# A change to a kernel

A Trainium2 kernel in Tile for eight cores. Each change is traced through the code before it is run; then its result is given, and at the end why.

## The inputs

From the reference program:

~~~python
kernel_name = 'mk_audio_tower_d1_tok_audfeat768_r4_da238d'
~~~

The reference program's inputs, by name, type and shape, before any split over the cores:

~~~text
x: bfloat16 [64, 256, 192]
L0_tok_W_w: bfloat16 [192, 192]
L0_tok_W_b: bfloat16 [192]
L0_tok_b: bfloat16 [192]
L0_tok_V_w: bfloat16 [1, 192]
L0_tok_V_b: bfloat16 [1]
L0_tok_P_w: bfloat16 [192, 192]
L0_tok_P_b: bfloat16 [192]
L0_attn_basis_w: bfloat16 [64, 192]
L0_attn_core: bfloat16 [64, 64]
L0_attn_head_residual: bfloat16 [12, 64, 64]
L0_attn_value_w: bfloat16 [192, 192]
L0_attn_value_b: bfloat16 [192]
L0_ffn_gate_weight: bfloat16 [8, 192]
L0_ffn_gate_bias: bfloat16 [8]
L0_ffn_w1: bfloat16 [8, 128, 192]
L0_ffn_w2: bfloat16 [8, 192, 128]
L0_ffn_w3: bfloat16 [8, 128, 192]
L0_ffn_sw1: bfloat16 [128, 192]
L0_ffn_sw2: bfloat16 [192, 128]
L0_ffn_sw3: bfloat16 [128, 192]
~~~

## The kernel

This version passes the check below.

~~~python
import concourse.bass as bass
import concourse.tile as tile
from concourse import mybir
from concourse.libnrt import (
    PhysicalAddress,
    get_dma_mask_from_physical,
    logical_to_physical_core_id,
)
F32 = mybir.dt.float32
BF = mybir.dt.bfloat16
FH = mybir.dt.float16
AF = mybir.ActivationFunctionType
OP = mybir.AluOpType
AX = mybir.AxisListType
NB = 8
P = 127
D = 192
NH = 12
E = 9
EPS = 1e-5
def input_shard_spec():
    return {"x": (("core_a", "core_b", "hbm"), None, None)}
def _gather_route(arm):
    me = arm.logical % 8
    dst = logical_to_physical_core_id(arm.logical - me, arm.node_id_4, trn_type="TRN2")
    src = logical_to_physical_core_id(arm.logical, arm.node_id_4, trn_type="TRN2")
    pa = PhysicalAddress.from_phys(dst)
    return me, pa.rid, pa.pnc, get_dma_mask_from_physical(src, dst)
def kernel(tc, ins, outs):
    nc = tc.nc
    out = outs[0][:]
    ins = {k: v[:] for k, v in ins.items()}
    with (
        tc.tile_pool(name="const", bufs=1) as cp,
        tc.tile_pool(name="work", bufs=2) as wp,
        tc.tile_pool(name="small", bufs=3) as sp,
        tc.tile_pool(name="psb", bufs=3, space=bass.MemoryType.PSUM) as pb,
        tc.tile_pool(name="pss", bufs=2, space=bass.MemoryType.PSUM) as ps,
    ):
        _body(tc, nc, ins, out, cp, wp, sp, pb, ps)
def _body(tc, nc, ins, out, cp, wp, sp, pb, ps):
    V, S, G, T, SY = nc.vector, nc.scalar, nc.gpsimd, nc.tensor, nc.sync
    def big(dtype=F32):
        if dtype == BF:
            return pb.tile([128, 2, 1024], BF, name="big", tag="big")
        return pb.tile([128, 2, 512], F32, name="big", tag="big")
    def small(dtype=F32):
        if dtype != F32:
            return ps.tile([128, 1024], dtype, name="sml", tag="sml")
        return ps.tile([128, 512], F32, name="sml", tag="sml")
    x = ins["x"]
    xt = cp.tile([128, NB, 2, D], BF, name="xt")
    xs = cp.tile([128, NB, 2, D], BF, name="xs")
    W1 = cp.tile([128, 320], BF, name="W1")
    W2 = cp.tile([64, 320], BF, name="W2")
    Ww = ins["L0_tok_W_w"]
    for q in range(4):
        b0 = q * 2
        SY.dma_start(out=xt[:, b0:b0 + 2], in_=x[b0:b0 + 2].rearrange("b (j l) f -> j b l f", l=2))
    S.dma_start(out=W1[:, 0:192], in_=Ww[0:128, :])
    S.dma_start(out=W1[:, 192:256], in_=Ww[0:128, 128:192])
    S.dma_start(out=W2[:, 0:192], in_=Ww[128:192, :])
    S.dma_start(out=W2[:, 192:256], in_=Ww[128:192, 128:192])
    bW = cp.tile([128, 2], BF, name="bW")
    bb = cp.tile([128, 2], BF, name="bb")
    for t_, src in ((bW, ins["L0_tok_W_b"]), (bb, ins["L0_tok_b"])):
        G.dma_start(out=t_[:, 0:1], in_=src[0:128].unsqueeze(1))
        for l in range(2):
            G.dma_start(out=t_[64 * l:64 * l + 64, 1:2], in_=src[128:192].unsqueeze(1))
    Vc = cp.tile([128, 3], BF, name="Vc")
    V.memset(Vc[:], 0.0)
    vw = ins["L0_tok_V_w"]
    G.dma_start(out=Vc[:, 0:1], in_=vw[0, 0:128].unsqueeze(1))
    for l in range(2):
        G.dma_start(out=Vc[64 * l:64 * l + 64, 1 + l:2 + l], in_=vw[0, 128:192].unsqueeze(1))
    vb_bc = cp.tile([128, 1], BF, name="vbb")
    G.dma_start(out=vb_bc[:], in_=ins["L0_tok_V_b"].partition_broadcast(128))
    ident = cp.tile([128, 128], BF, name="ident")
    G.memset(ident[:], 0.0)
    G.affine_select(out=ident[:], in_=ident[:], compare_op=OP.not_equal, fill=1.0, base=0,
                    pattern=[[-1, 128]], channel_multiplier=1)
    idh = cp.tile([128, 128], FH, name="idh")
    G.tensor_copy(out=idh[:], in_=ident[:])
    for h in range(2):
        b0 = 4 * h
        SY.dma_start(out=xs[0:P, b0:b0 + 4],
                     in_=x[b0:b0 + 4, 2:256, :].rearrange("b (j l) f -> j b l f", l=2))
    Paug = cp.tile([96, 2, 193], BF, name="Paug")
    SY.dma_start(out=Paug[:, :, 0:192], in_=ins["L0_tok_P_w"].rearrange("(c p) f -> p c f", p=96))
    SY.dma_start(out=Paug[:, :, 192:193], in_=ins["L0_tok_P_b"].rearrange("(c p one) -> p c one", p=96, one=1))
    bas = cp.tile([64, D], BF, name="bas")
    SY.dma_start(out=bas[:], in_=ins["L0_attn_basis_w"][:, :])
    val = cp.tile([96, 2, D], BF, name="val")
    SY.dma_start(out=val[:], in_=ins["L0_attn_value_w"].rearrange("(c p) f -> p c f", p=96))
    core = cp.tile([64, 64], BF, name="core")
    SY.dma_start(out=core[:], in_=ins["L0_attn_core"][:, :])
    hr = cp.tile([64, NH, 64], BF, name="hr")
    SY.dma_start(out=hr[:], in_=ins["L0_attn_head_residual"].rearrange("h r s -> r h s"))
    vbias = cp.tile([128, D], BF, name="vbias")
    SY.dma_start(out=vbias[:], in_=ins["L0_attn_value_b"].partition_broadcast(128))
    gw = cp.tile([8, D], BF, name="gw")
    SY.dma_start(out=gw[:], in_=ins["L0_ffn_gate_weight"][:, :])
    gbias = cp.tile([128, 8], BF, name="gbias")
    SY.dma_start(out=gbias[:], in_=ins["L0_ffn_gate_bias"].partition_broadcast(128))
    w13 = cp.tile([128, E, 2, D], BF, name="w13")
    SY.dma_start(out=w13[:, 0:8, 0, :], in_=ins["L0_ffn_w1"].rearrange("e i d -> i e d"))
    SY.dma_start(out=w13[:, 0:8, 1, :], in_=ins["L0_ffn_w3"].rearrange("e i d -> i e d"))
    SY.dma_start(out=w13[:, 8, 0, :], in_=ins["L0_ffn_sw1"][:, :])
    SY.dma_start(out=w13[:, 8, 1, :], in_=ins["L0_ffn_sw3"][:, :])
    w2n = cp.tile([96, E, 2, 128], BF, name="w2n")
    for c in range(2):
        SY.dma_start(out=w2n[:, 0:8, c, :], in_=ins["L0_ffn_w2"][:, 96 * c:96 * c + 96, :].rearrange("e p i -> p e i"))
        SY.dma_start(out=w2n[:, 8, c, :], in_=ins["L0_ffn_sw2"][96 * c:96 * c + 96, :])
    WA = cp.tile([128, 3, 128], BF, name="WA")
    WB = cp.tile([128, 2, 128], BF, name="WB")
    BD = cp.tile([128, 128], BF, name="BD")
    V.memset(WA[:, 1:3, :], 0.0)
    V.memset(WB[:], 0.0)
    V.memset(BD[:], 0.0)
    biasT = cp.tile([128, 2], F32, name="biasT")
    V.tensor_tensor(out=biasT[:], in0=bW[:], in1=bb[:], op=OP.add)
    pw = small(BF)
    T.transpose(pw[:, 0:128], W1[:, 0:128], ident[:])
    T.transpose(pw[:, 128:192], W2[:, 0:128], ident[0:64, 0:64])
    T.transpose(pw[:, 192:320], W1[:, 128:256], ident[:])
    T.transpose(pw[:, 320:384], W2[:, 128:256], ident[0:64, 0:64])
    V.tensor_copy(out=WA[:, 0, :], in_=pw[:, 0:128])
    V.tensor_copy(out=WA[:, 1, 0:64], in_=pw[:, 128:192])
    V.tensor_copy(out=WA[:, 2, 64:128], in_=pw[:, 128:192])
    for l in range(2):
        r = slice(64 * l, 64 * l + 64)
        V.tensor_copy(out=WB[r, l, :], in_=pw[r, 192:320])
        V.tensor_copy(out=BD[r, 64 * l:64 * l + 64], in_=pw[r, 320:384])
    xT1 = cp.tile([128, 2, 2, 512], BF, name="xT1")
    xT2 = cp.tile([128, 2, 512], BF, name="xT2")
    A1 = cp.tile([128, 2, 2, 512], BF, name="A1")
    A2 = cp.tile([128, 2, 512], BF, name="A2")
    w = cp.tile([128, NB, 4], F32, name="w")
    B = cp.tile([128, NB, 4, P], FH, name="B")
    attT = cp.tile([128, 2, NB * P], FH, name="attT")
    V.memset(attT[96:97, :, :], 1.0)
    def tok_a(h):
        t1 = big(BF)
        for q in range(4):
            for l in range(2):
                T.transpose(t1[:, 0, l * 512 + q * 128:l * 512 + q * 128 + 128], xt[:, 4 * h + q, l, 0:128], ident[:])
        V.tensor_copy(out=xT1[:, h].rearrange("p l n -> p (l n)"), in_=t1[:, 0, :])
        xc = wp.tile([128, 4, 2, 64], BF, name="xc")
        V.tensor_copy(out=xc[:], in_=xt[:, 4 * h:4 * h + 4, :, 128:192])
        for q in range(4):
            T.transpose(t1[:, 1, q * 128:q * 128 + 128], xc[:, q].rearrange("p l f -> p (l f)"), ident[:])
        S.copy(out=xT2[:, h, :], in_=t1[:, 1, 0:512])
    def tok_b(h):
        a = big()
        for l in range(2):
            T.matmul(a[:, l, :], lhsT=WA[:, 0, :], rhs=xT1[:, h, l, :], start=True, stop=False)
            T.matmul(a[:, l, :], lhsT=WB[:, l, :], rhs=xT2[:, h, :], start=False, stop=True)
        S.activation(out=A1[:, h], in_=a[:], func=AF.Tanh, bias=biasT[:, 0:1])
        a2 = small()
        T.matmul(a2[:], lhsT=WA[:, 1, :], rhs=xT1[:, h, 0, :], start=True, stop=False)
        T.matmul(a2[:], lhsT=WA[:, 2, :], rhs=xT1[:, h, 1, :], start=False, stop=False)
        T.matmul(a2[:], lhsT=BD[:], rhs=xT2[:, h, :], start=False, stop=True)
        S.activation(out=A2[:, h], in_=a2[:], func=AF.Tanh, bias=biasT[:, 1:2])
    def tok_c(h):
        sc = small()
        for q in range(4):
            for s in range(2):
                c0 = q * 4 + 2 * s
                n0 = q * 128 + s
                T.matmul(sc[0:P, c0:c0 + 2], lhsT=A2[:, h, n0:n0 + P], rhs=Vc[:, 1:3], start=True, stop=False, skip_group_check=True)
                for l in range(2):
                    T.matmul(sc[0:P, c0 + l:c0 + l + 1], lhsT=A1[:, h, l, n0:n0 + P], rhs=Vc[:, 0:1], start=False, stop=True, skip_group_check=True)
        s4 = sp.tile([128, 4, 4], F32, name="s4")
        V.tensor_scalar(out=s4[0:P].rearrange("p a b -> p (a b)"), in0=sc[0:P, 0:16], scalar1=vb_bc[0:P], scalar2=None, op0=OP.add)
        mx = sp.tile([128, 4], F32, name="mx4")
        V.tensor_reduce(out=mx[0:P], in_=s4[0:P], axis=AX.X, op=OP.max)
        V.tensor_tensor(out=s4[0:P], in0=s4[0:P], in1=mx[0:P].unsqueeze(2).to_broadcast([P, 4, 4]), op=OP.subtract)
        e4 = sp.tile([128, 4, 4], F32, name="e4")
        S.activation(out=e4[0:P], in_=s4[0:P], func=AF.Exp)
        z4 = sp.tile([128, 4], F32, name="z4")
        V.tensor_reduce(out=z4[0:P], in_=e4[0:P], axis=AX.X, op=OP.add)
        r4 = sp.tile([128, 4], F32, name="r4")
        V.reciprocal(out=r4[0:P], in_=z4[0:P])
        V.tensor_tensor(out=w[0:P, 4 * h:4 * h + 4, :], in0=e4[0:P], in1=r4[0:P].unsqueeze(2).to_broadcast([P, 4, 4]), op=OP.mult)
        for q in range(4):
            b = 4 * h + q
            G.affine_select(out=B[0:P, b], in_=w[0:P, b, :].unsqueeze(2).to_broadcast([P, 4, P]),
                            compare_op=OP.is_equal, fill=0.0, base=0, pattern=[[0, 4], [-1, P]], channel_multiplier=1)
    def tok_d(h):
        at = big()
        for q in range(4):
            b = 4 * h + q
            for c in range(2):
                for k in range(4):
                    src = (xt if k < 2 else xs)[0:P, b, k % 2, 96 * c:96 * c + 96]
                    T.matmul(at[0:96, c, q * P:q * P + P], lhsT=src, rhs=B[0:P, b, k, :], start=(k == 0), stop=(k == 3))
        V.tensor_copy(out=attT[0:96, 0, h * 508:h * 508 + 508], in_=at[0:96, 0, 0:508])
        S.copy(out=attT[0:96, 1, h * 508:h * 508 + 508], in_=at[0:96, 1, 0:508])
    R = cp.tile([96, 2, 512], FH, name="R")
    Wall = cp.tile([128, 2, 512], FH, name="Wall")
    Mh = cp.tile([128, NH, 64], BF, name="Mh")
    basc = cp.tile([64, D], FH, name="basc")
    valc = cp.tile([96, 2, D], FH, name="valc")
    def prep_proj():
        G.memset(Mh[64:128], 0.0)
        bm = sp.tile([64, 1], F32, name="bm")
        V.tensor_reduce(out=bm[:], in_=bas[:], axis=AX.X, op=OP.add)
        V.tensor_scalar(out=bm[:], in0=bm[:], scalar1=1.0 / D, scalar2=None, op0=OP.mult)
        V.tensor_scalar(out=basc[:], in0=bas[:], scalar1=bm[:], scalar2=None, op0=OP.subtract)
        vm = sp.tile([96, 2], F32, name="vm")
        V.tensor_reduce(out=vm[:], in_=val[:], axis=AX.X, op=OP.add)
        V.tensor_scalar(out=vm[:], in0=vm[:], scalar1=1.0 / D, scalar2=None, op0=OP.mult)
        for c in range(2):
            V.tensor_scalar(out=valc[:, c, :], in0=val[:, c, :], scalar1=vm[:, c:c + 1], scalar2=None, op0=OP.subtract)
        rp = small(FH)
        for c in range(2):
            o = c * 256
            T.transpose(rp[0:96, o:o + 64], basc[:, 96 * c:96 * c + 96], idh[0:64, 0:64])
            for c2 in range(2):
                T.transpose(rp[0:96, o + 64 + 96 * c2:o + 160 + 96 * c2], valc[:, c2, 96 * c:96 * c + 96], idh[0:96, 0:96])
        G.memset(R[:, :, 0:192], 0.0)
        rv = rp[0:96, 0:512].rearrange("p (c n) -> p c n", c=2)
        V.tensor_copy(out=R[:, :, 192:256], in_=rv[:, :, 0:64])
        V.tensor_copy(out=R[:, :, 256:512], in_=rv[:, :, 0:256])
        for c in range(2):
            G.tensor_copy(out=R[:, c, 96 * c:96 * c + 96], in_=ident[0:96, 0:96])
        wp_ = big()
        for c in range(2):
            m = 96 if c == 0 else 97
            for k in range(2):
                T.matmul(wp_[0:m, c, :], lhsT=Paug[:, k, 96 * c:96 * c + m], rhs=R[:, k, :], start=(k == 0), stop=(k == 1))
        V.tensor_copy(out=Wall[0:96, 0, :], in_=wp_[0:96, 0, :])
        V.tensor_copy(out=Wall[0:97, 1, :], in_=wp_[0:97, 1, :])
        hs = sp.tile([64, 64], F32, name="hs")
        V.tensor_reduce(out=hs[:], in_=hr[:].rearrange("p h s -> p s h"), axis=AX.X, op=OP.add)
        cm = sp.tile([64, 64], F32, name="cm")
        V.tensor_tensor(out=cm[:], in0=core[:], in1=hs[:], op=OP.subtract)
        V.tensor_scalar(out=cm[:], in0=cm[:], scalar1=1.0 / (8 * NH), scalar2=None, op0=OP.mult)
        V.scalar_tensor_tensor(out=Mh[0:64], in0=hr[:], scalar=0.125, in1=cm[:].unsqueeze(1).to_broadcast([64, NH, 64]),
                               op0=OP.mult, op1=OP.add)
    hsb = cp.tile([128, NB, D], F32, name="hsb")
    vaug = cp.tile([128, NB, NH, 17], BF, name="vaug")
    G.memset(vaug[:], 1.0)
    latd = cp.tile([128, NB, 128], BF, name="latd")
    latEO = cp.tile([128, 2, NB * P], BF, name="latEO")
    G.memset(latEO[:], 0.0)
    Qs = cp.tile([128, 6, NB * P], BF, name="Qs")
    mhalf = cp.tile([128, 1], F32, name="mhalf")
    G.memset(mhalf[:], -0.5)
    def rstd_of(st, n):
        mv = sp.tile([128, 2], F32, name="mv")
        V.bn_aggr(out=mv[0:P], in_=st[0:P])
        rs = sp.tile([128, 1], F32, name="rs")
        ve = sp.tile([128, 1], F32, name="ve")
        V.tensor_scalar(out=ve[0:P], in0=mv[0:P, 1:2], scalar1=EPS, scalar2=None, op0=OP.add)
        G.tensor_tensor(out=rs[0:P], in0=ve[0:P], in1=mhalf[0:P], op=OP.pow)
        return mv, rs
    def proj(h):
        for q in range(4):
            b = 4 * h + q
            pj = small()
            T.matmul(pj[0:P, :], lhsT=attT[0:96, 0, b * P:b * P + P], rhs=Wall[0:96, 0, :], start=True, stop=False)
            T.matmul(pj[0:P, :], lhsT=attT[0:97, 1, b * P:b * P + P], rhs=Wall[0:97, 1, :], start=False, stop=True)
            st = sp.tile([128, 6], F32, name="st")
            V.bn_stats(out=st[0:P], in_=pj[0:P, 0:192])
            mv, rs = rstd_of(st, P)
            S.copy(out=hsb[0:P, b, :], in_=pj[0:P, 0:192])
            S.activation(out=latd[0:P, b, :], in_=pj[0:P, 192:320], func=AF.Copy, scale=rs[0:P])
            V.scalar_tensor_tensor(out=vaug[0:P, b, :, 0:16], in0=pj[0:P, 320:512].rearrange("p (h e) -> p h e", h=NH),
                                   scalar=rs[0:P], in1=vbias[0:P].rearrange("p (h e) -> p h e", h=NH), op0=OP.mult, op1=OP.add)
        lt = small(BF)
        for q in range(4):
            T.transpose(lt[:, q * 128:q * 128 + P], latd[0:P, 4 * h + q, :], ident[0:P, 0:P])
        hh = slice(h * 508, h * 508 + 508)
        lv = lt[:, 0:512].rearrange("p (q n) -> p q n", q=4)[:, :, 0:P]
        V.tensor_copy(out=latEO[0:64, 0, hh].rearrange("p (q n) -> p q n", q=4), in_=lv[0:64])
        V.tensor_copy(out=latEO[64:128, 1, hh].rearrange("p (q n) -> p q n", q=4), in_=lv[64:128])
        for pr in range(0, 6, 2):
            qp = big()
            for u in range(2):
                T.matmul(qp[:, u, 0:508], lhsT=Mh[:, 2 * (pr + u):2 * (pr + u) + 2, :], rhs=latEO[:, 0, hh], start=True, stop=True)
            if pr == 2:
                S.copy(out=Qs[:, pr:pr + 2, hh], in_=qp[:, :, 0:508])
            else:
                V.tensor_copy(out=Qs[:, pr:pr + 2, hh], in_=qp[:, :, 0:508])
    h2 = cp.tile([128, NB, D], F32, name="h2")
    xn2 = cp.tile([128, NB, D], FH, name="xn2")
    def attn(b):
        bs = slice(b * P, b * P + P)
        cx = small()
        for g in range(2):
            sT = big()
            for par in range(2):
                T.matmul(sT[0:P, par, 0:381], lhsT=latEO[:, par, bs], rhs=Qs[:, 3 * g:3 * g + 3, bs], start=True, stop=True)
            ex = wp.tile([128, 2, 381], BF, name="ex", bufs=4)
            S.activation(out=ex[0:P], in_=sT[0:P, :, 0:381], func=AF.Exp)
            for u in range(3):
                for par in range(2):
                    hd = 2 * (3 * g + u) + par
                    T.matmul(cx[0:P, hd * 17:hd * 17 + 17], lhsT=ex[0:P, par, u * P:u * P + P], rhs=vaug[0:P, b, hd, :],
                             start=True, stop=True, skip_group_check=True)
        cv = cx[0:P, 0:204].rearrange("p (h e) -> p h e", h=NH)
        rz = sp.tile([128, NH], F32, name="rz")
        V.reciprocal(out=rz[0:P], in_=cv[:, :, 16])
        cn = sp.tile([128, NH, 16], F32, name="cn")
        V.tensor_tensor(out=cn[0:P], in0=cv[:, :, 0:16], in1=rz[0:P].unsqueeze(2).to_broadcast([P, NH, 16]), op=OP.mult)
        G.tensor_tensor(out=h2[0:P, b, :], in0=cn[0:P].rearrange("p h e -> p (h e)"), in1=hsb[0:P, b, :], op=OP.add)
        st = sp.tile([128, 6], F32, name="st")
        V.bn_stats(out=st[0:P], in_=h2[0:P, b, :])
        mv, rs = rstd_of(st, P)
        V.tensor_scalar(out=xn2[0:P, b, :], in0=h2[0:P, b, :], scalar1=mv[0:P, 0:1], scalar2=rs[0:P], op0=OP.subtract, op1=OP.mult)
    w13T = cp.tile([96, E, 2, 2, 128], BF, name="w13T")
    w2T = cp.tile([128, E, D], BF, name="w2T")
    gT = cp.tile([96, 2, 8], BF, name="gT")
    def prep_ffn():
        pg = small(BF)
        for c in range(2):
            T.transpose(pg[0:96, 8 * c:8 * c + 8], gw[:, 96 * c:96 * c + 96], ident[0:8, 0:8])
        V.tensor_copy(out=gT[:], in_=pg[0:96, 0:16].rearrange("p (c e) -> p c e", c=2))
        for e in range(E):
            pt = small(BF)
            for wh in range(2):
                for c in range(2):
                    o = (wh * 2 + c) * 128
                    T.transpose(pt[0:96, o:o + 128], w13[:, e, wh, 96 * c:96 * c + 96], ident[:])
            pt2 = pt[:, 512:704]
            for c in range(2):
                T.transpose(pt2[:, 96 * c:96 * c + 96], w2n[:, e, c, :], ident[0:96, 0:96])
            src = pt[0:96, 0:512].rearrange("p (a n) -> p a n", a=4)
            dst = w13T[:, e].rearrange("p a b n -> p (a b) n")
            if e % 2:
                S.copy(out=dst, in_=src)
                S.copy(out=w2T[:, e, :], in_=pt2)
            else:
                V.tensor_copy(out=dst, in_=src)
                V.tensor_copy(out=w2T[:, e, :], in_=pt2)
    selb = cp.tile([128, 8], F32, name="selb")
    tie = cp.tile([128, 8], F32, name="tie")
    def prep_gate():
        for e in range(8):
            G.memset(tie[:, e:e + 1], -2e-7 * e)
        G.tensor_tensor(out=selb[:], in0=gbias[:], in1=tie[:], op=OP.add)
    cwT_d = nc.dram_tensor("cwT_d", [2, 32, P], BF)
    recv = cp.tile([128, 8, NB, D], BF, name="recv")
    osb = cp.tile([128, NB, D], BF, name="osb")
    cwb = cp.tile([128, 2, 4, 8, P], BF, name="cwb")
    def ffn_norm(h):
        xp = small(FH)
        for c in range(2):
            for q in range(4):
                T.transpose(xp[0:96, c * 512 + q * 128:c * 512 + q * 128 + P], xn2[0:P, 4 * h + q, 96 * c:96 * c + 96], idh[0:P, 0:P])
        xnT = wp.tile([96, 2, 508], FH, name="xnT")
        V.tensor_copy(out=xnT[:].rearrange("p c (q n) -> p c q n", q=4),
                      in_=xp[0:96, :].rearrange("p (c q n) -> p c q n", c=2, q=4)[:, :, :, 0:P])
        lg = small()
        for q in range(4):
            for c in range(2):
                T.matmul(lg[0:P, 8 * q:8 * q + 8], lhsT=xnT[:, c, q * P:q * P + P], rhs=gT[:, c, :], start=(c == 0), stop=(c == 1))
        th = sp.tile([128, 32], F32, name="th")
        S.activation(out=th[0:P], in_=lg[0:P, 0:32], func=AF.Tanh, scale=0.5)
        sg = sp.tile([128, 4, 8], F32, name="sg")
        V.tensor_scalar(out=sg[0:P].rearrange("p a b -> p (a b)"), in0=th[0:P], scalar1=0.5, scalar2=0.5, op0=OP.mult, op1=OP.add)
        sv = sp.tile([128, 4, 8], F32, name="sv")
        V.tensor_tensor(out=sv[0:P], in0=sg[0:P], in1=selb[0:P].unsqueeze(1).to_broadcast([P, 4, 8]), op=OP.add)
        gs = sp.tile([128, 4, 8], F32, name="gs")
        V.memset(gs[0:P, :, 4:8], -1e30)
        svp = sv[0:P].rearrange("p a (g k) -> p a g k", k=2)
        V.tensor_tensor(out=gs[0:P, :, 0:4], in0=svp[:, :, :, 0], in1=svp[:, :, :, 1], op=OP.add)
        m8 = sp.tile([128, 4, 8], F32, name="m8")
        for q in range(4):
            V.max(out=m8[0:P, q, :], in_=gs[0:P, q, :])
        gm = sp.tile([128, 4, 4], F32, name="gm")
        V.tensor_tensor(out=gm[0:P], in0=gs[0:P, :, 0:4], in1=m8[0:P, :, 1:2].to_broadcast([P, 4, 4]), op=OP.is_lt)
        ms = sp.tile([128, 4, 8], F32, name="ms")
        V.scalar_tensor_tensor(out=ms[0:P].rearrange("p a (g k) -> p (a g) k", k=2),
                               in0=gm[0:P].rearrange("p a g -> p (a g)").unsqueeze(2).to_broadcast([P, 16, 2]),
                               scalar=-1e30, in1=sv[0:P].rearrange("p a (g k) -> p (a g) k", k=2), op0=OP.mult, op1=OP.add)
        m9 = sp.tile([128, 4, 8], F32, name="m9")
        for q in range(4):
            V.max(out=m9[0:P, q, :], in_=ms[0:P, q, :])
        sel = sp.tile([128, 4, 8], F32, name="sel")
        V.tensor_tensor(out=sel[0:P], in0=ms[0:P], in1=m9[0:P, :, 1:2].to_broadcast([P, 4, 8]), op=OP.is_ge)
        V.tensor_tensor(out=sel[0:P], in0=sel[0:P], in1=sg[0:P], op=OP.mult)
        sm = sp.tile([128, 4], F32, name="sm")
        V.tensor_reduce(out=sm[0:P], in_=sel[0:P], axis=AX.X, op=OP.add)
        V.tensor_scalar(out=sm[0:P], in0=sm[0:P], scalar1=1e-6, scalar2=None, op0=OP.add)
        rc = sp.tile([128, 4], F32, name="rc")
        V.reciprocal(out=rc[0:P], in_=sm[0:P])
        cw = sp.tile([128, 4, 8], BF, name="cw")
        V.tensor_tensor(out=cw[0:P], in0=sel[0:P], in1=rc[0:P].unsqueeze(2).to_broadcast([P, 4, 8]), op=OP.mult)
        ct = small(BF)
        T.transpose(ct[0:32, 0:P], cw[0:P].rearrange("p a b -> p (a b)"), ident[0:P, 0:P])
        cs = sp.tile([32, P], BF, name="cs")
        V.tensor_copy(out=cs[:], in_=ct[0:32, 0:P])
        SY.dma_start(out=cwT_d[h], in_=cs[:])
        SY.dma_start(out=cwb[:, h].rearrange("p a e n -> p (a e n)"),
                     in_=cwT_d[h].rearrange("a n -> (a n)").partition_broadcast(128))
        return xnT
    def ffn(h, xnT):
        gg = wp.tile([128, E, 508], BF, name="gg")
        for e in [8, 0, 1, 2, 3, 4, 5, 6, 7]:
            hp = big()
            for wh in range(2):
                for c in range(2):
                    T.matmul(hp[:, wh, 0:508], lhsT=w13T[:, e, wh, c, :], rhs=xnT[:, c, :], start=(c == 0), stop=(c == 1))
            sl = wp.tile([128, 508], BF, name="sl", bufs=3)
            S.activation(out=sl[:], in_=hp[:, 0, 0:508], func=AF.Silu)
            V.tensor_tensor(out=gg[:, e, :], in0=hp[:, 1, 0:508], in1=sl[:], op=OP.mult)
            if e < 8:
                V.tensor_tensor(out=gg[:, e, :].rearrange("p (a n) -> p a n", a=4), in0=gg[:, e, :].rearrange("p (a n) -> p a n", a=4),
                                in1=cwb[:, h, :, e, :], op=OP.mult)
        for q2 in range(2):
            y = small()
            for u in range(2):
                q = 2 * q2 + u
                for i, e in enumerate([8, 0, 1, 2, 3, 4, 5, 6, 7]):
                    T.matmul(y[0:P, u * D:u * D + D], lhsT=gg[:, e, q * P:q * P + P], rhs=w2T[:, e, :], start=(i == 0), stop=(i == 8))
            b0 = 4 * h + 2 * q2
            V.tensor_tensor(out=osb[0:P, b0:b0 + 2].rearrange("p a d -> p (a d)"), in0=y[0:P, 0:2 * D],
                            in1=h2[0:P, b0:b0 + 2].rearrange("p a d -> p (a d)"), op=OP.add)
    ov = out.rearrange("(r b) p d -> r p b d", b=NB)
    def send(cc, hlf):
        hb = slice(4 * hlf, 4 * hlf + 4)
        for arm in tc.SwitchCoreId([mybir.EngineType.Pool], n=256):
            me, rid, pnc, mask = _gather_route(arm)
            if me == 0:
                n = 0
                for r in range(1, 8):
                    src = logical_to_physical_core_id(arm.logical + r, arm.node_id_4, trn_type="TRN2")
                    n += bin(get_dma_mask_from_physical(src, int(arm) % 128)).count("1")
                cc.wait_entry_barrier(synchronizes=[recv[:]])
                cc.wait_inc(cc.sems[hlf], n, acquire=[recv[:]])
            else:
                cc.remote_dma(recv[0:P, me, hb, :], osb[0:P, hb, :], remote_sem=cc.sems[hlf],
                              pid=pnc, routing_id=rid, dma_engine_mask=mask)
        SY.dma_start(out=ov[0, :, hb], in_=osb[0:P, hb])
        for r in range(1, 8):
            SY.dma_start(out=ov[r, :, hb], in_=recv[0:P, r, hb])
    tok_a(0)
    tok_b(0)
    tok_a(1)
    tok_b(1)
    tok_c(0)
    prep_proj()
    tok_c(1)
    tok_d(0)
    tok_d(1)
    proj(0)
    prep_gate()
    V.memset(recv[:], 0.0)
    proj(1)
    with tc.collective(replica_groups=[list(range(8))], shared_outs=[recv[:]], sems=2) as cc:
        for b in range(4):
            attn(b)
        prep_ffn()
        xn_0 = ffn_norm(0)
        for b in range(4, 8):
            attn(b)
        ffn(0, xn_0)
        send(cc, 0)
        xn_1 = ffn_norm(1)
        ffn(1, xn_1)
        send(cc, 1)
~~~

## The check

Each version is built for the chip and then run in the instruction-level simulator with its race detector on. The run must end, and the outputs must be finite and agree with the reference within bounds. A version can fail by a data race, a semaphore race, a deadlock, NaN or inf, wrong values, a read of memory that it has not written, or a refusal by the build. The simulator fills memory that was never written with NaN and refuses most reads of bytes that still belong to an earlier tile. Tile gives a tile its slot at its first write; tiles of one tag take their slots in the order in which the code first writes them, while other ready work may be reordered; a deadlock over slots is found when the kernel is built.

## Change 1, to the kernel above

~~~diff
--- before.py
+++ after.py
@@ -54,33 +54,33 @@
     W1 = cp.tile([128, 320], BF, name="W1")
     W2 = cp.tile([64, 320], BF, name="W2")
     Ww = ins["L0_tok_W_w"]
-    for q in range(4):
-        b0 = q * 2
-        SY.dma_start(out=xt[:, b0:b0 + 2], in_=x[b0:b0 + 2].rearrange("b (j l) f -> j b l f", l=2))
-    S.dma_start(out=W1[:, 0:192], in_=Ww[0:128, :])
-    S.dma_start(out=W1[:, 192:256], in_=Ww[0:128, 128:192])
-    S.dma_start(out=W2[:, 0:192], in_=Ww[128:192, :])
-    S.dma_start(out=W2[:, 192:256], in_=Ww[128:192, 128:192])
-    bW = cp.tile([128, 2], BF, name="bW")
-    bb = cp.tile([128, 2], BF, name="bb")
-    for t_, src in ((bW, ins["L0_tok_W_b"]), (bb, ins["L0_tok_b"])):
-        G.dma_start(out=t_[:, 0:1], in_=src[0:128].unsqueeze(1))
-        for l in range(2):
-            G.dma_start(out=t_[64 * l:64 * l + 64, 1:2], in_=src[128:192].unsqueeze(1))
-    Vc = cp.tile([128, 3], BF, name="Vc")
-    V.memset(Vc[:], 0.0)
-    vw = ins["L0_tok_V_w"]
-    G.dma_start(out=Vc[:, 0:1], in_=vw[0, 0:128].unsqueeze(1))
-    for l in range(2):
-        G.dma_start(out=Vc[64 * l:64 * l + 64, 1 + l:2 + l], in_=vw[0, 128:192].unsqueeze(1))
-    vb_bc = cp.tile([128, 1], BF, name="vbb")
-    G.dma_start(out=vb_bc[:], in_=ins["L0_tok_V_b"].partition_broadcast(128))
     ident = cp.tile([128, 128], BF, name="ident")
     G.memset(ident[:], 0.0)
     G.affine_select(out=ident[:], in_=ident[:], compare_op=OP.not_equal, fill=1.0, base=0,
                     pattern=[[-1, 128]], channel_multiplier=1)
     idh = cp.tile([128, 128], FH, name="idh")
     G.tensor_copy(out=idh[:], in_=ident[:])
+    S.dma_start(out=W1[:, 0:192], in_=Ww[0:128, :])
+    S.dma_start(out=W2[:, 0:192], in_=Ww[128:192, :])
+    for q in range(4):
+        b0 = q * 2
+        SY.dma_start(out=xt[:, b0:b0 + 2], in_=x[b0:b0 + 2].rearrange("b (j l) f -> j b l f", l=2))
+    G.tensor_copy(out=W1[:, 192:256], in_=W1[:, 128:192])
+    G.tensor_copy(out=W2[:, 192:256], in_=W2[:, 128:192])
+    vec = cp.tile([128, 2, 3], BF, name="vec")
+    srcs = (ins["L0_tok_W_b"], ins["L0_tok_b"], ins["L0_tok_V_w"][0])
+    for k in range(3):
+        S.dma_start(out=vec[:, 0, k:k + 1], in_=srcs[k][0:128].unsqueeze(1))
+    for k in range(3):
+        for l in range(2):
+            G.dma_start(out=vec[64 * l:64 * l + 64, 1, k:k + 1], in_=srcs[k][128:192].unsqueeze(1))
+    Vc = cp.tile([128, 3], BF, name="Vc")
+    V.memset(Vc[:], 0.0)
+    V.tensor_copy(out=Vc[:, 0:1], in_=vec[:, 0, 2:3])
+    for l in range(2):
+        V.tensor_copy(out=Vc[64 * l:64 * l + 64, 1 + l:2 + l], in_=vec[64 * l:64 * l + 64, 1, 2:3])
+    vb_bc = cp.tile([128, 1], BF, name="vbb")
+    G.dma_start(out=vb_bc[:], in_=ins["L0_tok_V_b"].partition_broadcast(128))
     for h in range(2):
         b0 = 4 * h
         SY.dma_start(out=xs[0:P, b0:b0 + 4],
@@ -118,7 +118,7 @@
     V.memset(WB[:], 0.0)
     V.memset(BD[:], 0.0)
     biasT = cp.tile([128, 2], F32, name="biasT")
-    V.tensor_tensor(out=biasT[:], in0=bW[:], in1=bb[:], op=OP.add)
+    V.tensor_tensor(out=biasT[:], in0=vec[:, :, 0], in1=vec[:, :, 1], op=OP.add)
     pw = small(BF)
     T.transpose(pw[:, 0:128], W1[:, 0:128], ident[:])
     T.transpose(pw[:, 128:192], W2[:, 0:128], ident[0:64, 0:64])
@@ -138,7 +138,7 @@
     w = cp.tile([128, NB, 4], F32, name="w")
     B = cp.tile([128, NB, 4, P], FH, name="B")
     attT = cp.tile([128, 2, NB * P], FH, name="attT")
-    V.memset(attT[96:97, :, :], 1.0)
+    G.memset(attT[96:97, 1, :], 1.0)
     def tok_a(h):
         t1 = big(BF)
         for q in range(4):
@@ -341,7 +341,7 @@
             G.memset(tie[:, e:e + 1], -2e-7 * e)
         G.tensor_tensor(out=selb[:], in0=gbias[:], in1=tie[:], op=OP.add)
     cwT_d = nc.dram_tensor("cwT_d", [2, 32, P], BF)
-    recv = cp.tile([128, 8, NB, D], BF, name="recv")
+    stage = nc.dram_tensor("stage", [8, NB, P, D], BF)[:]
     osb = cp.tile([128, NB, D], BF, name="osb")
     cwb = cp.tile([128, 2, 4, 8, P], BF, name="cwb")
     def ffn_norm(h):
@@ -419,8 +419,8 @@
             V.tensor_tensor(out=osb[0:P, b0:b0 + 2].rearrange("p a d -> p (a d)"), in0=y[0:P, 0:2 * D],
                             in1=h2[0:P, b0:b0 + 2].rearrange("p a d -> p (a d)"), op=OP.add)
     ov = out.rearrange("(r b) p d -> r p b d", b=NB)
-    def send(cc, hlf):
-        hb = slice(4 * hlf, 4 * hlf + 4)
+    def send(cc, k, b0, n_b):
+        hb = slice(b0, b0 + n_b)
         for arm in tc.SwitchCoreId([mybir.EngineType.Pool], n=256):
             me, rid, pnc, mask = _gather_route(arm)
             if me == 0:
@@ -428,14 +428,16 @@
                 for r in range(1, 8):
                     src = logical_to_physical_core_id(arm.logical + r, arm.node_id_4, trn_type="TRN2")
                     n += bin(get_dma_mask_from_physical(src, int(arm) % 128)).count("1")
-                cc.wait_entry_barrier(synchronizes=[recv[:]])
-                cc.wait_inc(cc.sems[hlf], n, acquire=[recv[:]])
+                cc.wait_entry_barrier(synchronizes=[stage])
+                cc.wait_inc(cc.sems[k], n, acquire=[stage])
             else:
-                cc.remote_dma(recv[0:P, me, hb, :], osb[0:P, hb, :], remote_sem=cc.sems[hlf],
+                cc.remote_dma(stage[me, hb].rearrange("b p d -> p b d"), osb[0:P, hb, :], remote_sem=cc.sems[k],
                               pid=pnc, routing_id=rid, dma_engine_mask=mask)
         SY.dma_start(out=ov[0, :, hb], in_=osb[0:P, hb])
-        for r in range(1, 8):
-            SY.dma_start(out=ov[r, :, hb], in_=recv[0:P, r, hb])
+        of = out.rearrange("(r b) p d -> r b (p d)", b=NB)
+        sf = stage.rearrange("r b p d -> r b (p d)")
+        SY.dma_start(out=of[1:8, hb].rearrange("r b n -> r (b n)").rearrange("r (u n) -> r u n", u=16),
+                     in_=sf[1:8, hb].rearrange("r b n -> r (b n)").rearrange("r (u n) -> r u n", u=16))
     tok_a(0)
     tok_b(0)
     tok_a(1)
@@ -447,17 +449,16 @@
     tok_d(1)
     proj(0)
     prep_gate()
-    V.memset(recv[:], 0.0)
     proj(1)
-    with tc.collective(replica_groups=[list(range(8))], shared_outs=[recv[:]], sems=2) as cc:
+    with tc.collective(replica_groups=[list(range(8))], shared_outs=[stage], sems=4) as cc:
         for b in range(4):
             attn(b)
         prep_ffn()
         xn_0 = ffn_norm(0)
         for b in range(4, 8):
             attn(b)
+        xn_1 = ffn_norm(1)
         ffn(0, xn_0)
-        send(cc, 0)
-        xn_1 = ffn_norm(1)
+        send(cc, 0, 0, 4)
         ffn(1, xn_1)
-        send(cc, 1)
+        send(cc, 1, 4, 4)
~~~

### Trace

1. The hunks in order.
 - Load hunk: `ident` and `idh` move up. Columns 192:256 of `W1` and `W2` now come from `G.tensor_copy` instead of a DMA. `bW`, `bb` and the `Vc` DMAs give way to `vec` [128, 2, 3] plus `V.tensor_copy`.
 - Bias hunk: `biasT` adds two strided views of `vec`.
 - `attT` hunk: the memset moves to Pool and covers plane 1 only.
 - Staging hunk: SBUF `recv` becomes DRAM `stage` [8, 8, 127, 192].
 - `send` hunk: takes `k, b0, n_b`; the barrier, acquire and remote destination name `stage`; seven output DMAs become one DRAM-to-DRAM DMA.
 - Schedule hunk: `V.memset(recv[:], 0.0)` goes, `sems=4`, and `ffn_norm(1)` runs before `ffn(0, xn_0)`.

2. `W1` and `W2`. The DMA writes columns 0:192, and the copy reads 128:192 and writes 192:256. Is the source landed? The read overlaps the DMA's destination in the same tile, so Tile makes it a dependency. `W2` has 64 partitions and both sides use all of them. The transposes read `W1[:, 128:256]` and `W2[:, 128:256]`, which are DMA columns 128:192 plus copied columns 192:256. Both operands are bf16 in SBUF, which Pool can reach. All bytes read have a writer.

3. `vec`. For k=0,1,2 the S DMA writes `vec[:, 0, k]` from `srcs[k][0:128]`. The G DMAs with l=0 write partitions 0:64 and with l=1 partitions 64:128 of `vec[:, 1, k]` from elements 128:192. That covers 2×3 columns on 128 partitions, six of six. `srcs[2]` is `L0_tok_V_w[0]`, a 192-element row as in the old `vw[0, 128:192]`. `biasT[:, 0]` is W_b + tok_b for features 0:128, and `biasT[:, 1]` is the same sum for 128:192 repeated. These match the old values.

4. `Vc`. The memset zeroes three columns. Then column 0 takes `vec[:, 0, 2]`, rows 0:64 of column 1 and rows 64:128 of column 2 take `vec[.., 1, 2]`. Input and output of each copy start on the same partition, 0 or 64. The write-after-write on `Vc` is tracked by Tile even on one engine. The values equal those of the removed DMAs.

5. `attT`. Does any reader still want row 96 of plane 0? `proj` reads `attT[0:96, 0, ...]` and `attT[0:97, 1, ...]`. `tok_d` writes `attT[0:96, ...]` in both planes. Row 96 is read in plane 1 only, which the Pool memset covers for all 1016 columns. This closes.

6. The reordered norm. Does an extra live tile starve a slot? `xnT` in `work` has two buffers; `xn_0` and `xn_1` fill both and there is no third. `sl` and `gg` keep their order. The small tiles have three buffers and two calls. The `sml` tag has two PSUM slots: `ffn_norm(1)` first-writes `xp`, `lg`, `ct` after the last `cx` of `attn(7)` and before the `y` tiles of `ffn(0)`. Each is evacuated by V or S work that needs no later `sml` tile, so no cycle forms. `cwb[:, 1]` and `cwT_d[1]` differ from half 0. `attn(4..7)` fills `xn2` and `h2` for batches 4 to 7 before `ffn_norm(1)`.

7. `send` shapes. For k=0, `hb` is 0:4; for k=1, 4:8. The remote destination `stage[me, hb].rearrange("b p d -> p b d")` is [127, 4, 192] and the source `osb[0:P, hb, :]` is [127, 4, 192]. The last dim is contiguous, 384 bytes. me=1 writes row 1 and me=7 row 7; rows do not overlap.

8. Output DMA. `of[1:8, hb]` is [7, 4, 24384]; merging b and n gives [7, 97536], since b steps exactly 24384 elements. Split by 16, this is [7, 16, 6096], with 12192-byte runs. `stage` row r has the same layout, with 195072 elements per row. Both sides name r=1..7, batches `hb`, so element for element they agree. The Trainium skill's DMA page takes the engine count from the slowest dim, which gives 7 here: slower, still legal. Descriptors per engine are far under 65,535.

9. Semaphores. n counts the mask bits of the seven senders. Half 0 uses `cc.sems[0]` and half 1 uses `cc.sems[1]`; indices 2 and 3 receive no increment and no wait. Each wait can be met only by its own half's seven DMAs. No two halves share a count.

10. Order on core 0. `cc.wait_inc(cc.sems[k], n, acquire=[stage])` precedes the output DMA that reads `stage`; that read meets the acquire through the same tensor name, as `cwT_d` orders write and read through DRAM. Could half 1 arrivals overlap the half 0 read? Those touch batches 4:8 and the read touches 0:4, so the bytes are disjoint. The removed memset was a local write that senders had to follow; with no local write to `stage`, the entry barrier has less to cover.

11. Who writes `stage` on cores 1 to 7? Only the `me == 0` core receives. The SY output DMA stands outside the switch, so cores 1 to 7 copy rows 1:8 of an unwritten DRAM tensor, NaN by the simulator's fill, into their own `out`. Before, these rows were zero from the memset. Does this count? In the passing version those cores' outputs held zeros in seven of eight rows and could not agree with a full reference, so the comparison must rest on core 0's output. There, all of rows 1:8 are written by remote DMAs before the wait passes, and row 0 comes from `osb`. No engine computes on the stale rows. The copy could still be flagged as a read of unwritten memory on those cores; the printed lines leave that open.

12. Remote DMA into DRAM. The Trainium skill's hang page speaks of a remote DMA into HBM as a normal form, so the memory is reachable. No crossbar transpose is in the kernel, so that hang condition does not arise.

13. Weighing. Load, bias, norm order, shapes and semaphores close. The riskiest new access is the output DMA's read of `stage`; on core 0 it closes by `cc.wait_inc(cc.sems[k], n, acquire=[stage])`. The remaining exposure is the unwritten `stage` on cores 1 to 7, which would surface as a read of unwritten memory or NaN if every core's copy is policed. A pass is the likelier forecast, with that reservation.

Verdict before the run: it passes the check (chance of passing: 62 in 100).

### Result

The version produced NaN or inf.

~~~text
concourse.bass_interp.WorkerFailure: Worker process crashed during simulation: 3 (exit code 1)
Worker 3 raised bass_rust.NonfiniteError: stage has 682752 nan elements, 100%
~~~

## Trying a fix

Step 11 found this: worker 3 reads `stage[1:8, hb]`, 7·4·127·192 = 682752 elements, all NaN, after `V.memset(recv[:], 0.0)` went without a counterpart. The repair must zero rows 1:8 before the collective, which also keeps the receivers' entry barrier meaningful and every core's output finite.

~~~diff
--- before.py
+++ after.py
@@ -450,4 +450,8 @@
     proj(0)
     prep_gate()
+    zt = cp.tile([128, 1524], BF, name="zt")
+    V.memset(zt[:], 0.0)
+    for r in range(1, 8):
+        SY.dma_start(out=stage[r].rearrange("b p d -> (b p d)").rearrange("(u n) -> u n", u=128), in_=zt[:])
     proj(1)
     with tc.collective(replica_groups=[list(range(8))], shared_outs=[stage], sems=4) as cc:
~~~

Each row of `stage` has 8·127·192 = 195072 = 128·1524 elements, so seven DMAs fill rows 1:8 exactly. Tile orders the output read after them. `zt` takes 3048 bytes per partition where `recv` took 24576. The new risk is the zero writes on core 0 against arriving remote writes; the entry barrier on `stage` should order them, as it did for `recv`. A hidden second fault remains possible. Chance of passing: 80 in 100.

The patched version passed the check.

The run confirms that seven zero fills before the collective leave no NaN in the copied rows; the patched version was not run on a chip. The patch cures the read on cores 1 to 7 and keeps the DRAM staging; on core 0 the count already covered it. It gives up having no local write to `stage`. "must zero rows 1:8" is too strong: any finite fill ahead of the copy would keep NaN out of it.

## Why change 1 failed

The rule that decides comes from the check: memory never written holds NaN, and a DMA that reads it is stopped. The wait gives the sending cores no data: a read after the join waits for the largest count over the arms, and the join pads the arms that announce less, so there it goes ahead with nothing landed. Before the change the fill of `recv` protected these reads on every core.

On a chip the sending cores would copy stale HBM bytes into rows 1 to 7 of their own `out`, which no core computes on; only the checker objects.

The trace in hindsight. Step 11 found the place and then let it go because the comparison "must rest on core 0's output". That inference about the comparison may hold, but it does not answer the check, which can fail a read of NaN or of unwritten memory on any core. Step 13 kept this only as a reservation and forecast a pass, although the copy is certain on every schedule of those cores.

Step 10 treated the removed memset only as a write that senders had to follow. It was also the only initialiser of `recv` on cores 1 to 7, and the patched version puts that role back for `stage`. The same step closed the order for core 0 and did not ask what the wait amounts to on a core whose arm announces no count. The shape and byte counts of steps 7 and 8 hold on recount.

To carry over. When a gather buffer loses its memset or moves to fresh DRAM, check for each core, not only the receiver, who writes it before each read that the core makes of it; a result that is not compared can still fail on NaN.
